# A change to a kernel

A Trainium2 kernel in raw Bass. Each change is traced through the code before it is run; then its result is given, and at the end why.

## The inputs

The reference program's inputs, by name, type and shape:

~~~text
x: float32 [2, 1024, 256]
ctx_1024: float32 [2, 77, 256]
fside_1x16xSxS2_0: float32 [1, 16, 1024, 77]
mask_BxS2_bk0: bool [2, 77]
g_xattn: float32 [4]
g_ffn: float32 [4]
L0_xattn_Wq: float32 [256, 256]
L0_xattn_bq: float32 [256]
L0_xattn_Wk: float32 [256, 256]
L0_xattn_bk: float32 [256]
L0_xattn_Wv: float32 [256, 256]
L0_xattn_bv: float32 [256]
L0_xattn_Wp: float32 [256, 256]
L0_xattn_bp: float32 [256]
L0_ffn_W_fc: float32 [1024, 256]
L0_ffn_b_fc: float32 [1024]
L0_ffn_A_fc: float32 [16, 256]
L0_ffn_B_fc: float32 [1024, 16]
L0_ffn_W_proj: float32 [256, 1024]
L0_ffn_b_proj: float32 [256]
L0_ffn_A_proj: float32 [16, 1024]
L0_ffn_B_proj: float32 [256, 16]
L1_xattn_W_a: float32 [256, 256]
L1_xattn_W_p: float32 [100, 256]
L1_xattn_V_p: float32 [1, 100]
L1_ffn_ln_g: float32 [256]
L1_ffn_ln_b: float32 [256]
L1_ffn_w_qkv_l: float32 [256, 1536]
L1_ffn_w_out_l: float32 [512, 256]
L1_ffn_null_q: float32 [256]
L1_ffn_rt_q: float32 [1, 256]
L1_ffn_rt_kv: float32 [1, 256]
L1_ffn_rms_g: float32 [256]
L1_ffn_w_q_h: float32 [256, 512]
L1_ffn_w_kv_h: float32 [256, 8, 128]
L1_ffn_null_kv: float32 [2, 8, 64]
L1_ffn_w_out_h: float32 [512, 256]
L2_xattn_w_sim: float32 [768]
L2_xattn_b_sim: float32 [1]
L2_xattn_W_qv: float32 [1024, 256]
L2_xattn_b_qv: float32 [256]
L2_ffn_wf: float32 [256, 256]
L2_ffn_uf: float32 [256, 256]
L2_ffn_bf: float32 [256]
L2_ffn_wi: float32 [256, 256]
L2_ffn_ui: float32 [256, 256]
L2_ffn_bi: float32 [256]
L2_ffn_wc: float32 [256, 256]
L2_ffn_uc: float32 [256, 256]
L2_ffn_bc: float32 [256]
L2_ffn_wo: float32 [256, 256]
L2_ffn_uo: float32 [256, 256]
L2_ffn_bo: float32 [256]
L2_ffn_in_c: float32 [256]
L3_xattn_q_w: float32 [256, 256]
L3_xattn_q_b: float32 [256]
L3_xattn_k_w: float32 [256, 256]
L3_xattn_k_b: float32 [256]
L3_xattn_v_w: float32 [256, 256]
L3_xattn_v_b: float32 [256]
L3_xattn_o_w: float32 [256, 256]
L3_xattn_o_b: float32 [256]
L3_ffn_gate_w: float32 [16, 256]
L3_ffn_w1: float32 [16, 256, 128]
L3_ffn_w3: float32 [16, 256, 128]
L3_ffn_w2: float32 [16, 128, 256]
~~~

## The kernel

This version passes the check below. Parts that the changes do not touch are left out, as marked.

~~~python
from contextlib import ExitStack
import numpy as np
import concourse.bass as bass
from concourse import mybir
F32 = mybir.dt.float32
BF16 = mybir.dt.bfloat16
U8 = mybir.dt.uint8
ALU = mybir.AluOpType
ACT = mybir.ActivationFunctionType
AX = mybir.AxisListType
P = 128
B, S, D = 2, 1024, 256
NT = B * S // P
HT = S // P
DC = D // P
SC = 77
H16, HD16 = 16, 16
HPC = P // HD16
F0 = 1024
FC = F0 // P
RANK = 16
WIN, PSZ = 4, 100
H8, DH = 8, 64
HDH = H8 * DH
WINDOW = 64
HC = HDH // P
NQ, NKV = 256, 512
FETCH, SEQ_CAP = 9.0 / 8.0, 2048
NE, TOP, INTER = 16, 4, 128
EPS = 1e-5
NEG = -1e30
MAGIC = 12582912.0
PACKS = {
    "const": [("ident", P), ("headmask", HPC), ("ones", P), ("before", P), ("slots", NKV)],
# ... lines 35 to 41 stand in the diff
    "F": [(n, DC * D) for n in ("wf", "wi", "wc", "wo", "uf", "ui", "uc", "uo")] + [("bias", 3 * DC), ("c0", DC)],
    "G": [("wq", DC * D), ("wk", DC * D), ("wv", DC * D), ("wp", DC * D), ("bq", DC), ("bk", DC)],
    "H": [("gate", DC * NE)],
}
ROWS = {"A": [("bv", D), ("bp", D)], "B": [("bproj", D)], "D": [("rtq", D), ("rtkv", D), ("nullq", D), ("nv", HDH)],
        "E": [("bqv", D), ("bsim", 1)], "F": [("bo", D)], "G": [("bv", D), ("bp", D)]}
LOADS = {"A": 32, "B": 48, "C": 16, "D": 64, "E": 32, "F": 32, "G": 32, "H": 80}
def columns(pack):
    at, out = 0, {}
    for name, n in pack:
        out[name] = (at, at + n)
        at += n
    return out, at
class Chain:
    def __init__(self, eng, sem):
        self.eng, self.sem, self.base, self.k, self.i, self.per = eng, sem, 0, 0, None, 0
    def link(self, ins):
        ins.then_inc(self.sem, 1)
        self.k += 1
        if self.i is None:
            self.eng.wait_ge(self.sem, self.base + self.k)
        else:
            self.eng.wait_ge(self.sem, self.i * self.per + (self.base + self.k))
    def follow(self, ins):
        ins.then_inc(self.sem, 1)
        self.k += 1
        self.eng.wait_ge(self.sem, self.base + self.k - 1)
    def settle(self):
        self.eng.wait_ge(self.sem, self.base + self.k)
    def begin(self, i, per):
        self.base += self.k
        self.i, self.per, self.k = i, per, 0
    def end(self, trips):
        assert self.k == self.per, (self.k, self.per)
        self.base, self.i, self.k = self.base + trips * self.per, None, 0
def nth(i, per, k):
    return i * per + (k + 1)
TOTALS = {
    "xn_ready": {"A": 16, "B": 16, "C": 16, "D": 16, "E": 16, "F": 16, "G": 16, "H": 16},
    "xT_ps": {"A": 8, "B": 8, "C": 8, "D": 16, "E": 8, "F": 8, "G": 8, "H": 8},
    "xT_ready": {"A": 8, "B": 8, "C": 8, "D": 16, "E": 8, "F": 8, "G": 8, "H": 8},
    "x_new": {"A": 16, "B": 16, "C": 16, "D": 16, "E": 16, "F": 16, "G": 16, "H": 16},
    "y_ps": {"A": 16, "B": 16, "C": 16, "D": 16, "E": 16, "F": 8, "G": 16, "H": 16},
    "var": {"A": 1, "B": 1, "C": 1, "Dx": 1, "Dh": 1, "E": 1, "F": 1, "G": 1, "H": 1},
# ... lines 86 to 92 stand in the diff
    "o_ps": {"A": 32, "D": 32, "G": 32},
    "on_ready": {"A": 32, "D": 32, "G": 32},
    "oT_ps": {"A": 16, "D": 32, "G": 16},
    "oT_ready": {"A": 16, "D": 32, "G": 16},
    "a_ready": {"C": 2, "E": 8},
    "aT_ps": {"C": 4, "E": 8},
    "aT_ready": {"C": 4, "E": 8},
    "kv_ps": {"A": 1, "G": 1},
    "kv_ready": {"A": 1, "G": 1},
    "sub_ready": {"A": 32, "G": 32},
}
def done(layer, name):
    total = 0
    for each, count in TOTALS[name].items():
        if each == layer:
            return total
        total += count
def build(nc, ins, out):
    ctx = ExitStack()
    with ctx:
        def sb(name, shape, dt=F32):
            return ctx.enter_context(nc.sbuf_tensor(name, shape, dt))
        sems = {}
        def sem(name):
            if name not in sems:
                sems[name] = ctx.enter_context(nc.semaphore(name))
            return sems[name]
# ... lines 120 to 141 left out
        for name in ("G", "H"):
# ... lines 143 to 148 left out
        packs, pk = {}, {}
        for name, pack in PACKS.items():
            cols, n = columns(pack)
            packs[name] = place[name] if name in place else sb(f"pack_{name}", [P, n])
            pk[name] = {k: packs[name][:, a:b] for k, (a, b) in cols.items()}
# ... lines 154 to 158 left out
        ps = ctx.enter_context(nc.psum_tensor("ps", [P, 8, 512], F32))
        ident = pk["const"]["ident"]
        ones = pk["const"]["ones"]
        def carve(specs, base=work, at=0):
            views = {}
            for name, dims in specs:
                n = int(np.prod(dims))
# ... lines 166 to 185 left out
        A = carve([("xn", (B, D)), ("xnT", (DC, B * P)), ("qT", (DC, B * P)), ("sub", (2, HPC * SC)),
                   ("p", (2, HPC * SC)), ("pT", (2, HPC * P)), ("on", (2, P)), ("oT", (B, D)), ("tmp", (B, D)),
                   ("mx", (2, HPC)), ("den", (2, HPC)), ("em", (NU, HPC)), ("rden", (2, HPC))])
# ... lines 189 to 207 left out
        def heads16_pe(pe, L):
            w = pk[L]
# ... lines 210 to 222 left out
            def turn_x(n):
                for b in range(B):
                    pe.wait_ge(s("xn_ready"), nth(n, B, b) + done(L, "xn_ready"))
                    for c in range(DC):
                        mm = nc.tensor.transpose(ps[:, XT_BANK, c * D + b * P:c * D + (b + 1) * P],
                                                 A["xn"][:, b, c * P:(c + 1) * P], ident)
                mm.then_inc(s("xT_ps"), 1)
            def queries(n):
                pe.wait_ge(s("xT_ready"), nth(n, 1, 0) + done(L, "xT_ready"))
                for co in range(DC):
                    for ci in range(DC):
                        mm = nc.tensor.matmul(ps[:, Q_BANK, co * D:(co + 1) * D],
                                              w["wq"][:, ci * D + co * P:ci * D + (co + 1) * P],
                                              A["xnT"][:, ci, :], start=ci == 0, stop=ci == DC - 1)
                mm.then_inc(s("q_ps"), 1)
            def scores(i, u):
# ... lines 239 to 243 left out
                for k in range(2):
# ... lines 245 to 247 left out
                    if L == "G":
# ... lines 249 to 251 left out
                mm.then_inc(s("s_ps"), 1)
            def pair(i, more):
                def turn_p(u):
# ... lines 255 to 257 left out
                    for h in range(HPC):
                        mm = nc.tensor.transpose(ps[0:SC, PT_BANK + h // 4, h % 4 * P:(h % 4 + 1) * P],
                                                 A["p"][:, u % 2, h * SC:(h + 1) * SC], ident)
# ... lines 261 to 271 left out
                def turn_o(b):
# ... lines 273 to 275 left out
                    for c in range(DC):
                        mm = nc.tensor.transpose(OT_REG[:, c * P:(c + 1) * P], A["on"][:, (2 * b + c) % 2, :], ident)
                    mm.then_inc(s("oT_ps"), 1)
                def project(b):
                    pe.wait_ge(s("oT_ready"), nth(i, B, b) + done(L, "oT_ready"))
                    for c in range(DC):
                        mm = nc.tensor.matmul(Y_REG, A["oT"][:, b, c * P:(c + 1) * P], w["wp"][:, c * D:(c + 1) * D],
# ... lines 283 to 311 left out
        def heads16_act(act, L):
            s = lambda n: sem(n if n in TOTALS else f"{L}_{n}")
            def take_x(n):
                act.wait_ge(s("xT_ps"), nth(n, 1, 0) + done(L, "xT_ps"))
                nc.scalar.copy(A["xnT"], ps[:, XT_BANK, :].rearrange("p (c n) -> p c n", c=DC)).then_inc(s("xT_ready"), 1)
# ... lines 317 to 324 left out
            def pair(i, more):
                def take_pT(u):
# ... lines 327 to 329 left out
                    nc.scalar.copy(A["pT"][0:SC, u % 2, :].rearrange("p (k n) -> p k n", k=2),
                                   ps[0:SC, PT_BANK:PT_BANK + 2, :]).then_inc(s("pT_ready"), 1)
                def take_oT(b):
                    act.wait_ge(s("oT_ps"), nth(i, B, b) + done(L, "oT_ps"))
                    nc.scalar.copy(A["oT"][:, b, :], OT_REG).then_inc(s("oT_ready"), 1)
# ... lines 335 to 359 left out
        def heads16_dve(dve, L):
            link = chain_dve.link
            w = pk[L]
# ... lines 363 to 367 left out
            hm = pk["const"]["headmask"]
            for c in range(DC):
                for b in range(B):
                    link(ve.scalar_tensor_tensor(
                        out=KV["kbd"][:, c, b, :].rearrange("p (h s) -> p h s", h=HPC),
                        in0=ps[:, c, b * SC:(b + 1) * SC].rearrange("p (o s) -> p o s", o=1).to_broadcast([P, HPC, SC]),
                        scalar=w["bk"][:, c:c + 1], in1=hm.rearrange("p (h o) -> p h o", o=1).to_broadcast([P, HPC, SC]),
                        op0=ALU.add, op1=ALU.mult))
            if L == "G":
# ... lines 377 to 379 left out
                link(ve.tensor_scalar(maskrow[:, :, :].rearrange("p b s -> p (b s)"), small[0:1, 8:8 + B * SC], NEG, None, ALU.mult))
                link(ve.memset(onesb[:, :], 1.0))
            link(ve.memset(KV["vaug"][0:SC], 1.0))
            for b in range(B):
# ... lines 384 to 386 left out
                if L == "G":
# ... lines 388 to 404 left out
            def shift(i, j, u):
# ... lines 406 to 408 left out
                dve.wait_ge(s("s_ps"), nth(n, NU, u) + done(L, "s_ps"))
# ... lines 410 to 412 left out
                if L == "G":
# ... lines 414 to 424 left out
                ve.tensor_tensor(quad(A["sub"][:, u % 2, :]), src,
                                 m.rearrange("p (k h o) -> p k h o", k=2, o=1).to_broadcast([P, 2, 4, SC]),
                                 ALU.subtract).then_inc(s("sub_ready"), 1)
            def pair(i, j=None, more=True):
                n = i if j is None else i * 2 + j
                def normalise(u):
# ... lines 431 to 442 left out
                    ve.tensor_tensor(A["on"][:, u % 2, :].rearrange("p (h e) -> p h e", h=HPC), o[:, :, 0:HD16],
                                     A["rden"][:, u % 2, :].rearrange("p (h o) -> p h o", o=1).to_broadcast([P, HPC, HD16]),
                                     ALU.mult).then_inc(s("on_ready"), 1)
                def update(b):
                    dve.wait_ge(s("y_ps"), nth(n, B, b) + done(L, "y_ps"))
                    finish(n + b * HT, Y_REG, rw[L]["bp"], {"A": 0, "G": 3}[L], A["tmp"][:, b, :], s("x_new"))
# ... lines 449 to 505 left out
        def ffn_max_dve(dve):
            dve.wait_ge(sem("B_in"), LOADS["B"])
            for k, name in enumerate(("fc", "proj")):
                nc.vector.tensor_reduce(small[:, 300 + k:301 + k], pk["B"][name], AX.X, ALU.max,
                                        apply_absolute_value=True).then_inc(sem("B_absmax"), 1)
        def ffn_setup_pool(pool):
# ... lines 512 to 520 left out
            for k, name in enumerate(("fc", "proj")):
                w, q = pk["B"][name], quant
# ... lines 523 to 535 left out
        def ffn_setup_dve(dve):
            dve.wait_ge(sem("B_quantised"), 2)
            dve.wait_ge(sem("B_lora"), 1)
            for k, name in enumerate(("fc", "proj")):
                w = pk["B"][name]
# ... lines 541 to 543 left out
        def ffn_pe(pe):
            w, lo = pk["B"], pk["lora"]
# ... lines 546 to 556 left out
            def turn_x(n):
                for b in range(B):
                    pe.wait_ge(sem("xn_ready"), nth(n, B, b) + done("B", "xn_ready"))
                    for c in range(DC):
                        mm = nc.tensor.transpose(ps[:, 0, c * D + b * P:c * D + (b + 1) * P],
                                                 BW["xn"][:, b, c * P:(c + 1) * P], ident)
# ... lines 563 to 581 left out
                    mm.then_inc(sem("y_ps"), 1)
# ... lines 583 to 586 left out
        def ffn_act(act):
            def take_x(n):
                act.wait_ge(sem("xT_ps"), nth(n, 1, 0) + done("B", "xT_ps"))
                nc.scalar.copy(BW["xnT"], ps[:, 0, :].rearrange("p (c n) -> p c n", c=DC)).then_inc(sem("xT_ready"), 1)
            def pair(n, more):
                for f in range(FC):
                    act.wait_ge(sem("B_h_ps"), nth(n, FC // 2, f // 2))
                    nc.scalar.activation(BW["hT"][:, f, :], ps[:, 1 + f // 2, f % 2 * D:(f % 2 + 1) * D], ACT.Gelu,
                                         bias=pk["B"]["bfc"][:, f:f + 1]).then_inc(sem("B_h_ready"), 1)
                if more:
                    take_x(n + 1)
            take_x(0)
            with act.Fori(0, HT - 1) as i:
                pair(i, True)
            pair(HT - 1, False)
        def ffn_dve(dve):
            def normed(n):
                for b in range(B):
                    t = n + b * HT
                    nc.vector.tensor_scalar(BW["xn"][:, b, :], x[:, t, :], mean[:, t, :], rstd[:, t, :],
                                            ALU.subtract, ALU.mult).then_inc(sem("xn_ready"), 1)
            def pair(n, more):
                if more:
                    dve.wait_ge(sem("B_h_ps"), nth(n, FC // 2, 0))
                    normed(n + 1)
                for b in range(B):
                    dve.wait_ge(sem("y_ps"), nth(n, B, b) + done("B", "y_ps"))
                    finish(n + b * HT, ps[:, 5 + b, 0:D], rw["B"]["bproj"], 4, BW["tmp"][:, b, :], sem("x_new"))
            normed(0)
            with dve.Fori(0, HT - 1) as i:
                chain_dve.begin(i, 4)
                pair(i, True)
            chain_dve.end(HT - 1)
            pair(HT - 1, False)
        CG, CN = 2, HT // 2
# ... lines 622 to 634 stand in the diff
                for b in range(B):
                    pe.wait_ge(sem("xn_ready"), n * B + b + 1 + done("C", "xn_ready"))
                    for c in range(DC):
                        mm = nc.tensor.transpose(ps[:, n % 2, c * D + b * P:c * D + (b + 1) * P],
                                                 CW["xn"][:, n % 2, b, c * P:(c + 1) * P], ident)
                mm.then_inc(sem("xT_ps"), 1)
            def project_x(n):
                pe.wait_ge(sem("xT_ready"), n + 1 + done("C", "xT_ready"))
                for c in range(DC):
                    mm = nc.tensor.matmul(ps[0:PSZ, 2, 0:B * P], w["wp"][:, c * PSZ:(c + 1) * PSZ], CW["xnT"][:, n % 2, c, :],
# ... lines 645 to 651 stand in the diff
                for b in range(B):
                    for c in range(DC):
                        mm = nc.tensor.matmul(ps[:, 3 + n % 2, b * SC:(b + 1) * SC], CW["xnT"][:, n % 2, c, b * P:(b + 1) * P],
                                              CW["keys"][:, c, b * SC:(b + 1) * SC], start=c == 0, stop=c == DC - 1)
                pe.wait_ge(sem("C_hid_ready"), n + 1)
                for b in range(B):
                    mm = nc.tensor.matmul(ps[:, 3 + n % 2, B * SC + b:B * SC + b + 1], CW["hidT"][0:PSZ, b * P:(b + 1) * P],
                                          w["vp"][0:PSZ, :], start=True, stop=True)
                mm.then_inc(sem("s_ps"), 1)
            def turn_a(g, r):
                for k in range(4):
                    mm = nc.tensor.transpose(ps[0:SC, (6, 2)[r], k * P:(k + 1) * P],
                                             CW["dist"][:, g, (k % B) * CN + 2 * r + k // B, :], ident)
                mm.then_inc(sem("aT_ps"), 1)
            def weigh(g, r):
                pe.wait_ge(sem("aT_ready"), 2 * g + r + 1 + done("C", "aT_ready"))
                if g:
                    pe.wait_ge(sem("x_new"), 4 * (r + 1) + done("C", "x_new"))
                for k in range(4):
                    nc.tensor.matmul(ps[:, ((5, 7), (0, 1))[r][k // B], k % B * D:(k % B + 1) * D],
                                     CW["aT"][0:SC, r, k * P:(k + 1) * P], ctxN[:, k % B, :],
                                     start=True, stop=True).then_inc(sem("y_ps"), 1)
            turn_x(0)
            for n in range(HT):
                if n + 1 < HT:
                    turn_x(n + 1)
                project_x(n)
            for g in range(CG):
                pe.wait_ge(sem("a_ready"), g + 1 + done("C", "a_ready"))
                turn_a(g, 0)
                turn_a(g, 1)
                weigh(g, 0)
# ... lines 684 to 689 stand in the diff
                nc.scalar.copy(CW["xnT"][:, n % 2], ps[:, n % 2, :].rearrange("p (c n) -> p c n", c=DC)).then_inc(sem("xT_ready"), 1)
            def take_hidden(n):
                act.wait_ge(sem("C_hid_ps"), n + 1)
                nc.scalar.activation(CW["hidT"][0:PSZ, :], ps[0:PSZ, 2, 0:B * P], ACT.Tanh).then_inc(sem("C_hid_ready"), 1)
            def take_z(n):
                act.wait_ge(sem("C_score_taken"), n + 1)
                nc.scalar.activation(CW["ez"][:, n // CN, :, n % CN], ps[:, 3 + n % 2, B * SC:B * SC + B], ACT.Exp,
                                     scale=-1.0).then_inc(sem("C_ez_ready"), 1)
            def gauss(g):
                act.wait_ge(sem("C_d2_ready"), g + 1)
                nc.scalar.activation(CW["dist"][:, g], CW["dist"][:, g], ACT.Exp, scale=-0.5).then_inc(sem("C_gauss_ready"), 1)
            def exps(g):
                act.wait_ge(sem("C_sc_ready"), g + 1)
                nc.scalar.activation(CW["e"][:, g], CW["e"][:, g], ACT.Exp).then_inc(sem("C_e_ready"), 1)
            def take_aT(g, r):
                act.wait_ge(sem("aT_ps"), 2 * g + r + 1 + done("C", "aT_ps"))
                if g:
                    act.wait_ge(sem("y_ps"), 4 * (r + 1) + done("C", "y_ps"))
                nc.scalar.copy(CW["aT"][0:SC, r, :], ps[0:SC, (6, 2)[r], :]).then_inc(sem("aT_ready"), 1)
            take_x(0)
            for n in range(HT):
                if n + 1 < HT:
                    take_x(n + 1)
                take_hidden(n)
                take_z(n)
                if n == 4:
                    gauss(0)
                if n == 5:
                    exps(0)
            gauss(1)
            take_aT(0, 0)
            take_aT(0, 1)
            exps(1)
            take_aT(1, 0)
            take_aT(1, 1)
        def local_dve(dve):
# ... lines 726 to 732 stand in the diff
                for b in range(B):
                    t = n + b * HT
# ... lines 735 to 741 stand in the diff
                ez = CW["ez"][:, g].rearrange("p b n -> p (b n)")
                dve.wait_ge(sem("C_ez_ready"), CN * (g + 1))
                link(ve.tensor_scalar(pos[:, 0, :], ez, 1.0, None, ALU.add))
                link(ve.reciprocal(pos[:, 0, :], pos[:, 0, :]))
                link(ve.tensor_scalar(pos[:, 1, :], pos[:, 0, :], float(SC), None, ALU.mult))
                link(ve.tensor_tensor(CW["dist"][:, g], iota, over_s(pos[:, 1, :]), ALU.subtract))
                ve.tensor_tensor(CW["dist"][:, g], CW["dist"][:, g], CW["dist"][:, g], ALU.mult).then_inc(sem("C_d2_ready"), 1)
                link(ve.tensor_scalar(pos[:, 2, :], pos[:, 1, :], MAGIC, None, ALU.add))
                link(ve.tensor_scalar(pos[:, 2, :], pos[:, 2, :], MAGIC, None, ALU.subtract))
                link(ve.tensor_tensor(pos[:, 3, :], pos[:, 2, :], pos[:, 1, :], ALU.is_gt))
                link(ve.tensor_tensor(pos[:, 2, :], pos[:, 2, :], pos[:, 3, :], ALU.subtract))
                link(ve.tensor_tensor(CW["step"], edge, over_s(pos[:, 2, :], SC + 1), ALU.subtract))
                link(ve.tensor_scalar(CW["step"], CW["step"], 0.0, float(WIN), ALU.max, ALU.min))
                link(ve.tensor_tensor(CW["count"], CW["step"][:, :, 1:SC + 1], CW["step"][:, :, 0:SC], ALU.subtract))
            def shifted(g):
                e = CW["e"][:, g]
                link(ve.tensor_scalar(e, CW["count"], 0.0, NEG, ALU.is_equal, ALU.mult))
                link(ve.tensor_tensor(e, e, CW["score"][:, g].rearrange("p b n s -> p (b n) s"), ALU.add))
                link(ve.tensor_reduce(pos[:, 4, :], e, AX.X, ALU.max))
                ve.tensor_tensor(e, e, over_s(pos[:, 4, :]), ALU.subtract).then_inc(sem("C_sc_ready"), 1)
            def weights(g):
                e, a = CW["e"][:, g], CW["dist"][:, g]
                dve.wait_ge(sem("C_e_ready"), g + 1)
                link(ve.tensor_tensor(e, e, CW["count"], ALU.mult))
                link(ve.tensor_reduce(pos[:, 4, :], e, AX.X, ALU.add))
                link(ve.reciprocal(pos[:, 4, :], pos[:, 4, :]))
                dve.wait_ge(sem("C_gauss_ready"), g + 1)
                link(ve.tensor_tensor(a, a, e, ALU.mult))
                ve.tensor_tensor(a, a, over_s(pos[:, 4, :]), ALU.mult).then_inc(sem("a_ready"), 1)
            def update(g, r):
                for k in range(4):
                    t = g * CN + 2 * r + k // B + k % B * HT
                    if k % B == 0:
                        dve.wait_ge(sem("y_ps"), (2 * g + r) * 4 + k + B + done("C", "y_ps"))
# ... lines 776 to 781 stand in the diff
                take_score(n)
                if n + 2 < HT:
                    normed(n + 2)
                if n == 3:
                    counts(0)
                if n == 4:
                    shifted(0)
            counts(1)
            update(0, 0)
            shifted(1)
            update(0, 1)
            weights(1)
            update(1, 0)
            update(1, 1)
        EW = carve([("xn", (B, D)), ("xnT", (DC, B * P)), ("hqT", (DC, B * P)), ("ehT", (DC, B * P)), ("p", (B, SC)),
                    ("aT", (B * P,)), ("RT", (DC, B * SC)), ("simrow", (B * SC,)), ("sim", (NT, SC)), ("mx", (NT, 1)),
                    ("wgt", (NT,)), ("m", (2, B)), ("hc", (DC, B)), ("sum", (2, B, 1)), ("w14", (B, DC, D)), ("tmp", (B, D))])
        def sim_pe(pe):
            w = pk["E"]
            pe.wait_ge(sem("E_in"), LOADS["E"])
            pe.wait_ge(sem("E_setup"), 1)
            for c in range(DC):
                mm = nc.tensor.matmul(ps[0:1, 7, 0:B * SC], w["w2"][:, c:c + 1], ctxT[:, c, :], start=c == 0, stop=c == DC - 1)
            mm.then_inc(sem("E_row_ps"), 1)
            pe.wait_ge(sem("E_row_ready"), 1)
            def turn_x(n):
                for b in range(B):
                    pe.wait_ge(sem("xn_ready"), nth(n, B, b) + done("E", "xn_ready"))
                    for c in range(DC):
                        mm = nc.tensor.transpose(ps[:, 0, c * D + b * P:c * D + (b + 1) * P],
                                                 EW["xn"][:, b, c * P:(c + 1) * P], ident)
                mm.then_inc(sem("xT_ps"), 1)
            def similarity(n):
                pe.wait_ge(sem("xT_ready"), nth(n, 1, 0) + done("E", "xT_ready"))
                for b in range(B):
# ... lines 817 to 819 left out
                    nc.tensor.matmul(ps[:, 1 + b, 0:SC], ones[0:1, :], EW["simrow"][0:1, b * SC:(b + 1) * SC],
                                     start=False, stop=True).then_inc(sem("s_ps"), 1)
# ... lines 822 to 838 left out
            with pe.Fori(0, HT) as i:
                for b in range(B):
                    pe.wait_ge(sem("E_h_back"), nth(i, B, b))
                    for c in range(DC):
                        mm = nc.tensor.transpose(ps[:, 0, c * D + b * P:c * D + (b + 1) * P],
                                                 EW["xn"][:, b, c * P:(c + 1) * P], ident)
                mm.then_inc(sem("E_xT2_ps"), 1)
                pe.wait_ge(sem("a_ready"), nth(i, 1, 0) + done("E", "a_ready"))
                for b in range(B):
                    mm = nc.tensor.transpose(ps[0:SC, 1, b * P:(b + 1) * P], EW["p"][:, b, :], ident)
                mm.then_inc(sem("aT_ps"), 1)
                pe.wait_ge(sem("aT_ready"), nth(i, 1, 0) + done("E", "aT_ready"))
                for c in range(DC):
                    for b in range(B):
                        mm = nc.tensor.matmul(ps[:, 2, c * D + b * P:c * D + (b + 1) * P], ctxN[:, b, c * P:(c + 1) * P],
                                              EW["aT"][0:SC, b * P:(b + 1) * P], start=True, stop=True)
                mm.then_inc(sem("E_hq_ps"), 1)
                pe.wait_ge(sem("E_xT2_ready"), nth(i, 1, 0))
                pe.wait_ge(sem("x_new"), nth(i, B, B - 1) - B + done("E", "x_new"))
# ... lines 858 to 872 left out
                    mm.then_inc(sem("y_ps"), 1)
        def sim_pool(pool):
            with pool.Fori(0, HT) as i:
                for b in range(B):
                    pool.wait_ge(sem("xn_ready"), nth(i, B, b) + done("E", "xn_ready"))
# ... lines 878 to 890 left out
        def sim_act(act):
            with act.Fori(0, HT) as i:
                act.wait_ge(sem("xT_ps"), nth(i, 1, 0) + done("E", "xT_ps"))
                nc.scalar.copy(EW["xnT"], ps[:, 0, :].rearrange("p (c n) -> p c n", c=DC)).then_inc(sem("xT_ready"), 1)
# ... lines 895 to 897 left out
            with act.Fori(0, HT) as i:
# ... lines 899 to 903 left out
                nc.scalar.copy(EW["xnT"], ps[:, 0, :].rearrange("p (c n) -> p c n", c=DC)).then_inc(sem("E_xT2_ready"), 1)
                act.wait_ge(sem("aT_ps"), nth(i, 1, 0) + done("E", "aT_ps"))
                nc.scalar.copy(EW["aT"][0:SC, :], ps[0:SC, 1, 0:B * P]).then_inc(sem("aT_ready"), 1)
                act.wait_ge(sem("E_hq_ps"), nth(i, 1, 0))
                nc.scalar.copy(EW["hqT"], ps[:, 2, :].rearrange("p (c n) -> p c n", c=DC)).then_inc(sem("E_hq_ready"), 1)
        def sim_dve(dve):
            link, ve = chain_dve.link, nc.vector
            w = pk["E"]
            dve.wait_ge(sem("E_in"), LOADS["E"])
# ... lines 913 to 917 left out
            ve.tensor_scalar(EW["simrow"][0:1, :], ps[0:1, 7, 0:B * SC], rw["E"]["bsim"][0:1, :], None,
                             ALU.add).then_inc(sem("E_row_ready"), 1)
            norm_dve(dve, "E")
# ... lines 921 to 925 left out
            def pair(i, more):
                if more:
                    dve.wait_ge(sem("xT_ps"), nth(i, 1, 0) + done("E", "xT_ps"))
                    dve.wait_ge(sem("E_h_kept"), nth(i, B, B - 1))
                    normed(i + 1)
                for b in range(B):
                    t = i + b * HT
                    dve.wait_ge(sem("s_ps"), nth(i, B, b) + done("E", "s_ps"))
# ... lines 934 to 946 left out
            ve.tensor_tensor(wgt, mx, EW["m"][:, 1, :].rearrange("p (b o) -> p b o", o=1).to_broadcast([P, B, HT]),
# ... lines 948 to 952 left out
            link(ve.tensor_tensor(EW["hc"], ps[:, 3, 0:DC * B].rearrange("p (c b) -> p c b", c=DC),
                                  EW["m"][:, 0, :].rearrange("p (o b) -> p o b", o=1).to_broadcast([P, DC, B]), ALU.mult))
# ... lines 955 to 960 left out
            def weights(n):
                for b in range(B):
                    dve.wait_ge(sem("p_ready"), nth(n, B, b) + done("E", "p_ready"))
# ... lines 964 to 967 left out
            def update(i, more):
# ... lines 969 to 972 left out
                for b in range(B):
                    dve.wait_ge(sem("y_ps"), nth(i, B, b) + done("E", "y_ps"))
                    finish(i + b * HT, ps[:, 5 + b, 0:D], rw["E"]["bqv"], 2, EW["tmp"][:, b, :], sem("x_new"))
# ... lines 976 to 984 left out
        def rnn_pe(pe):
            w = pk["F"]
            pe.wait_ge(sem("F_in"), LOADS["F"])
            pe.wait_ge(sem("x_new"), NT + done("E", "x_new"))
            for g in range(3):
                for co in range(DC):
                    for ci in range(DC):
                        mm = nc.tensor.matmul(ps[:, 7, g * DC + co:g * DC + co + 1],
                                              w["u" + "fic"[g]][:, ci * D + co * P:ci * D + (co + 1) * P],
                                              w["c0"][:, ci:ci + 1], start=ci == 0, stop=ci == DC - 1)
            mm.then_inc(sem("F_u0_ps"), 1)
            def turn_x(n):
                for b in range(B):
                    pe.wait_ge(sem("xn_ready"), nth(n, B, b) + done("F", "xn_ready"))
                    for c in range(DC):
                        mm = nc.tensor.transpose(ps[:, 0, c * D + b * P:c * D + (b + 1) * P],
                                                 GW["xn"][:, b, c * P:(c + 1) * P], ident)
                mm.then_inc(sem("xT_ps"), 1)
            def gate_part(b, g, kind, v):
                for co in range(DC):
                    for ci in range(DC):
                        mm = nc.tensor.matmul(ps[:, 1 + 3 * b + g, co * P:(co + 1) * P],
                                              w[kind + "fic"[g]][:, ci * D + co * P:ci * D + (co + 1) * P], v[:, ci, :],
                                              start=kind == "w" and co == 0 and ci == 0,
# ... lines 1009 to 1030 left out
                mm.then_inc(sem("y_ps"), 1)
# ... lines 1032 to 1035 left out
        def rnn_act(act):
            def take_x(n):
                act.wait_ge(sem("xT_ps"), nth(n, 1, 0) + done("F", "xT_ps"))
                nc.scalar.copy(GW["xnT"], ps[:, 0, :].rearrange("p (c n) -> p c n", c=DC)).then_inc(sem("xT_ready"), 1)
            def pair(i, more):
                for b in range(B):
                    for g in range(3):
                        act.wait_ge(sem("F_z_ps"), nth(i, B * 3, b * 3 + g))
                        for co in range(DC):
                            a = nc.scalar.activation(GW[GATES[g]][:, co, :], ps[:, 1 + 3 * b + g, co * P:(co + 1) * P],
                                                     ACT.Tanh, bias=GW["bias"][:, b, g * DC + co:g * DC + co + 1],
# ... lines 1047 to 1049 left out
                    act.wait_ge(sem("y_ps"), nth(i, 1, 0) + done("F", "y_ps"))
# ... lines 1051 to 1057 left out
        def rnn_dve(dve):
            link, ve = chain_dve.link, nc.vector
            w = pk["F"]
# ... lines 1061 to 1073 left out
            def pair(i, more):
# ... lines 1075 to 1093 left out
                dve.wait_ge(sem("y_ps"), nth(i, 1, 0) + done("F", "y_ps"))
                ve.tensor_tensor(GW["y"], ps[:, 7, :].rearrange("p (b d) -> p b d", b=B),
                                 rw["F"]["bo"].rearrange("p (o d) -> p o d", o=1).to_broadcast([P, B, D]),
# ... lines 1097 to 1108 left out
        RT = carve([("s", (NG, HT)), ("u", (NG, HT)), ("y", (NG, HT + 1)), ("e", (NG, HT + 1)), ("sc", (NG, HT)), ("n", (NG, HT)),
                    ("tie", (NG, HT)), ("sure", (NG, HT)), ("sel", (NG, HT)), ("pos", (NG, HT)), ("one", (NG, HT)),
# ... lines 1111 to 1113 left out
        pos_cols = RT["pos"].rearrange("p g (t o) -> p (g t) o", o=1)
        flat32 = lambda v: v.rearrange("p g t -> p (g t)")
        def over_t(v):
            return v.rearrange("p (g o) -> p g o", o=1).to_broadcast([P, NG, HT])
# ... lines 1118 to 1127 left out
        def light_dve(dve):
            link, ve = chain_dve.link, nc.vector
            w, r = pk["D"], rw["D"]
# ... lines 1131 to 1154 left out
            with dve.Fori(0, B) as b:
# ... lines 1156 to 1172 left out
                def row_max(n, u):
                    dve.wait_ge(sem("s_ps"), nth(n, 2, u) + done("D", "s_ps"))
# ... lines 1175 to 1180 left out
                def normalise(n, u):
# ... lines 1182 to 1184 left out
                    ve.tensor_tensor(LW["on"][:, u, :].rearrange("p (h e) -> p h e", h=4),
                                     ps[:, 7, 0:D].rearrange("p (h e) -> p h e", h=4),
                                     LW["rs"][:, u, :].rearrange("p (h o) -> p h o", o=1).to_broadcast([P, 4, DH]),
                                     ALU.mult).then_inc(sem("on_ready"), 1)
                def update(n):
                    dve.wait_ge(sem("y_ps"), nth(n, 1, 0) + done("D", "y_ps"))
# ... lines 1191 to 1207 left out
        def light_act(act):
            w = pk["D"]
            with act.Fori(0, B) as b:
# ... lines 1211 to 1221 left out
                for m in range(HC * 3):
                    act.wait_ge(sem("D_k_ps"), nth(b, HC * 3, m))
                    nc.scalar.copy(LB["kT"][:, m // 3, m % 3 * (SPAN // 3):(m % 3 + 1) * (SPAN // 3)],
# ... lines 1225 to 1239 left out
                def take_oT(n, u):
                    act.wait_ge(sem("oT_ps"), nth(n, 2, u) + done("D", "oT_ps"))
                    nc.scalar.copy(LW["oT"][:, u, :], ps[:, 7, 0:D]).then_inc(sem("oT_ready"), 1)
# ... lines 1243 to 1257 left out
        def light_pe(pe):
            w = pk["D"]
            pe.wait_ge(sem("D_in"), LOADS["D"])
            pe.wait_ge(sem("D_zeros"), 1)
            with pe.Fori(0, B) as b:
                with pe.Fori(0, HT // 2) as i2:
                    for j in range(2):
                        n = b * HT + i2 * 2 + j
                        pe.wait_ge(sem("xn_ready"), n + 1 + done("D", "xn_ready"))
                        for c in range(DC):
                            mm = nc.tensor.transpose(ps[:, j, c * P:(c + 1) * P], LW["xn"][:, j, c * P:(c + 1) * P], ident)
# ... lines 1269 to 1295 left out
                def scores(n, i, u):
# ... lines 1297 to 1308 left out
                    mm.then_inc(sem("s_ps"), 1)
                def turn_p(n, u):
# ... lines 1311 to 1313 left out
                    for h in range(4):
                        for k in range(2):
                            m = 2 * h + k
                            mm = nc.tensor.transpose(ps[:, 5 + m // 4, m % 4 * P:(m % 4 + 1) * P],
                                                     LW["p"][:, u, h, k * P:(k + 1) * P], ident)
# ... lines 1319 to 1330 left out
                def turn_o(n, u):
                    pe.wait_ge(sem("on_ready"), nth(n, 2, u) + done("D", "on_ready"))
                    for c in range(2):
                        mm = nc.tensor.transpose(ps[:, 7, c * P:(c + 1) * P], LW["on"][:, u, c * P:(c + 1) * P], ident)
# ... lines 1335 to 1342 left out
                    mm.then_inc(sem("y_ps"), 1)
# ... lines 1344 to 1367 left out
        def route_dve(dve):
            link, ve = chain_dve.link, nc.vector
            s, u, y, e = RT["s"], RT["u"], RT["y"], RT["e"]
            for r, k in enumerate((NQ, NKV)):
                logk = float(np.log(np.float32(min(k * FETCH, SEQ_CAP))))
                link(ve.memset(RT["k"][:, r * B:(r + 1) * B], float(k)))
                link(ve.memset(RT["a"][:, r * B:(r + 1) * B], float(np.log(np.float32(S)) - np.float32(logk))))
# ... lines 1375 to 1377 left out
            with dve.Fori(0, SPELLS) as i:
# ... lines 1379 to 1384 left out
                for k in range(SPELL):
                    if k == 0:
                        link(ve.tensor_tensor(u, e[:, :, 0:HT], over_t(e[:, :, HT]), ALU.min))
                    else:
                        for r in range(2):
                            g = slice(r * B, (r + 1) * B)
                            link(ve.scalar_tensor_tensor(
                                out=u[:, g], in0=ps[:, 0, g].rearrange("p (g o) -> p g o", o=1).to_broadcast([P, B, HT]),
# ... lines 1393 to 1429 left out
            link(ve.scalar_tensor_tensor(out=flat32(RT["pos"]), in0=ps[:, 2, 0:NG * HT], scalar=1.0, in1=flat32(RT["sel"]),
                                         op0=ALU.add, op1=ALU.mult))
            link(ve.tensor_scalar(RT["pos"], RT["pos"], -1.0, None, ALU.add))
# ... lines 1433 to 1457 left out
        def route_pe(pe):
# ... lines 1459 to 1463 left out
            nc.tensor.transpose(ps[0:NG * HT, 0, 0:P], flat32(RT["sc"]), ident).then_inc(sem("D_scT_ps"), 1)
            def prefix(v, bank):
                out_ = ps[:, bank, 0:NG * HT].rearrange("p (g t) -> p g t", g=NG)
                nc.tensor.matmul(out_, pk["const"]["before"], v, start=True, stop=False, skip_group_check=True)
# ... lines 1468 to 1482 left out
        def heavy_dve(dve):
            link, ve = chain_dve.link, nc.vector
            w, r = pk["D"], rw["D"]
            link(ve.tensor_copy(RT["rmsg"], w["rmsg"]))
            slots = pk["const"]["slots"]
            with dve.Fori(0, B) as b:
# ... lines 1489 to 1509 left out
                for qc in range(QC):
# ... lines 1511 to 1535 left out
                    wide = lambda v: v.rearrange("p (h o) -> p h o", o=1).to_broadcast([P, H8, DH])
# ... lines 1537 to 1553 left out
        def heavy_act(act):
            with act.Fori(0, B) as b:
# ... lines 1556 to 1566 left out
                for m in range(4):
                    act.wait_ge(sem("D_selT_ps"), nth(b, 4, m))
                    nc.scalar.copy(HWK["selT"][:, m // 2, m % 2 * 512:(m % 2 + 1) * 512], ps[:, 4 + m, :]
                                   ).then_inc(sem("D_selT"), 1)
                for qc in range(QC):
# ... lines 1572 to 1581 left out
                    nc.scalar.copy(HWK["oT"], ps[:, 5, :].rearrange("p (c n) -> p c n", c=HC)).then_inc(sem("D_ohT"), 1)
        def heavy_pe(pe):
            w = pk["D"]
            with pe.Fori(0, B) as b:
# ... lines 1586 to 1598 left out
                for m in range(QC + KC):
# ... lines 1600 to 1602 left out
                    for c in range(DC):
                        mm = nc.tensor.transpose(ps[:, 6 + m % 2, c * P:(c + 1) * P], HWK["xg"][:, m % 2, c * P:(c + 1) * P], ident)
# ... lines 1605 to 1622 left out
                for m in range(4):
                    pe.wait_ge(sem("D_qh"), nth(b, HC, m))
                    for t in range(4):
                        mm = nc.tensor.transpose(ps[:, 4 + m, t * P:(t + 1) * P],
                                                 HB["selq"][:, m % 2 * 4 + t, m // 2 * P:(m // 2 + 1) * P], ident)
# ... lines 1628 to 1630 left out
                for qc in range(QC):
# ... lines 1632 to 1642 left out
                    def turn_p(h):
# ... lines 1644 to 1646 left out
                        for k in range(KC):
                            mm = nc.tensor.transpose(ps[:, 2 + h % 2, k * P:(k + 1) * P], HWK["p"][:, h % 2, k * P:(k + 1) * P], ident)
# ... lines 1649 to 1665 left out
                    for c in range(HC):
                        mm = nc.tensor.transpose(ps[:, 5, c * P:(c + 1) * P], HWK["o"][:, c * P:(c + 1) * P], ident)
# ... lines 1668 to 1692 left out
        def moe_pe(pe):
            w = pk["H"]
            pe.wait_ge(sem("H_in"), LOADS["H"])
            with pe.Fori(0, HT) as i:
                for b in range(B):
                    pe.wait_ge(sem("xn_ready"), nth(i, B, b) + done("H", "xn_ready"))
                    for c in range(DC):
                        mm = nc.tensor.transpose(ps[:, 0, c * D + b * P:c * D + (b + 1) * P],
                                                 MW["xn"][:, b, c * P:(c + 1) * P], ident)
# ... lines 1702 to 1714 left out
            with pe.Fori(0, NBLK) as i:
# ... lines 1716 to 1737 left out
                for t in range(4):
                    for c in range(DC):
                        mm = nc.tensor.transpose(ps[:, t, c * P:(c + 1) * P], MW["accT"][:, c, t * P:(t + 1) * P], ident)
                    mm.then_inc(sem("y_ps"), 1)
                pe.wait_ge(sem("x_new"), nth(i, 4, 3) + done("H", "x_new"))
        def moe_act(act):
            with act.Fori(0, HT) as i:
                act.wait_ge(sem("xT_ps"), nth(i, 1, 0) + done("H", "xT_ps"))
                nc.scalar.copy(xnT_all[:, :, :, bass.ds(i * P, P)],
                               ps[:, 0, :].rearrange("p (c b n) -> p c b n", c=DC, b=B)).then_inc(sem("H_xT_all"), 1)
                nc.scalar.copy(MW["xnT"], ps[:, 0, :].rearrange("p (c n) -> p c n", c=DC)).then_inc(sem("xT_ready"), 1)
            act.wait_ge(sem("H_lsub"), 1)
            nc.scalar.activation(MW["pr"], MW["pr"], ACT.Exp).then_inc(sem("H_exp"), 1)
            with act.Fori(0, NBLK) as i:
# ... lines 1752 to 1755 left out
                for c in range(DC):
                    nc.scalar.copy(MW["accT"][:, c, :], ps[:, 6 + c, :]).then_inc(sem("H_accT"), 1)
        def moe_dve(dve):
# ... lines 1759 to 1770 left out
            per_t = lambda v: v.rearrange("p (t o) -> p t o", o=1).to_broadcast([P, NT, NE])
# ... lines 1772 to 1795 left out
            link(ve.tensor_copy(identb, ident))
# ... lines 1797 to 1816 left out
                    dve.wait_ge(sem("y_ps"), nth(i, 4, t) + done("H", "y_ps"))
# ... lines 1818 to 1829 left out
        def _(sp):
# ... lines 1831 to 1843 left out
            for name in ("A", "B", "lora", "C", "D", "E", "F"):
# ... lines 1845 to 1849 left out
            load("G")
# ... lines 1851 to 1862 left out
        def _(act):
# ... lines 1864 to 1869 left out
            norm_act(act, "C")
# ... lines 1871 to 1876 left out
            norm_act(act, "E")
# ... lines 1878 to 1880 left out
            norm_act(act, "G")
            heads16_act(act, "G")
# ... lines 1883 to 1885 left out
        def _(pe):
# ... lines 1887 to 1895 left out
            heads16_pe(pe, "G")
            moe_pe(pe)
        @block.vector
        def _(dve):
            nonlocal chain_dve
            chain_dve = Chain(dve, sem("dve_chain"))
# ... lines 1902 to 1914 left out
            norm_dve(dve, "C")
            local_dve(dve)
            dve.wait_ge(sem("x_new"), NT + done("C", "x_new"))
# ... lines 1918 to 1924 left out
            dve.wait_ge(sem("x_new"), NT + done("E", "x_new"))
            rnn_dve(dve)
            dve.wait_ge(sem("x_new"), NT + done("F", "x_new"))
            norm_dve(dve, "G")
            heads16_dve(dve, "G")
            dve.wait_ge(sem("x_new"), NT + done("G", "x_new"))
            norm_dve(dve, "H")
            moe_dve(dve)
def chunked(w):
    k = w.shape[0] // P
    return w.reshape(k, P, -1).transpose(1, 0, 2).reshape(P, -1)
def kernel(**inputs):
    import ml_dtypes
    import concourse.bacc as bacc
    from concourse.bass_utils import run_bass_kernel_spmd
    v = {k: np.asarray(a) for k, a in inputs.items()}
    a, f = "L0_xattn_", "L0_ffn_"
    packs = {
        "const": [np.eye(P, dtype=np.float32), np.kron(np.eye(HPC), np.ones((HD16, 1))).astype(np.float32),
                  np.ones((P, P), np.float32), np.triu(np.ones((P, P), np.float32), 1),
                  np.broadcast_to(np.arange(NKV, dtype=np.float32), (P, NKV))],
        "pack_A": [chunked(v[a + "Wq"].T), chunked(v[a + "Wk"].T), chunked(v[a + "Wv"].T), chunked(v[a + "Wp"].T),
                   chunked(v[a + "bq"][:, None]), chunked(v[a + "bk"][:, None])],
        "pack_B": [chunked(v[f + "W_fc"].T), chunked(v[f + "W_proj"].T), chunked(v[f + "b_fc"][:, None])],
        "pack_lora": [v[f + "A_fc"], v[f + "B_fc"].T, v[f + "A_proj"], v[f + "B_proj"].T],
        "pack_G": [chunked(v["L3_xattn_" + n + "_w"].T) for n in "qkvo"]
                  + [chunked(v["L3_xattn_" + n + "_b"][:, None]) for n in "qk"],
    }
    wkv = v["L1_ffn_w_kv_h"]
    null_k = np.zeros((HDH, H8), np.float32)
# ... lines 1955 to 1964 stand in the diff
                   chunked(v["L1_ffn_rms_g"][:, None]), chunked(null_k)],
        "pack_E": [chunked(v["L2_xattn_W_qv"])] + [chunked(w[:, None]) for w in np.split(v["L2_xattn_w_sim"], 3)],
        "pack_F": [chunked(v["L2_ffn_" + n].T) for n in ("wf", "wi", "wc", "wo", "uf", "ui", "uc", "uo")]
                  + [chunked(v["L2_ffn_" + n][:, None]) for n in ("bf", "bi", "bc", "in_c")],
        "pack_H": [chunked(v["L3_ffn_gate_w"].T)],
    }
    rows = {
        "rows_D": [v["L1_ffn_rt_q"][0], v["L1_ffn_rt_kv"][0], v["L1_ffn_null_q"], v["L1_ffn_null_kv"][1].reshape(-1)],
        "rows_E": [v["L2_xattn_b_qv"], v["L2_xattn_b_sim"]],
        "rows_F": [v["L2_ffn_bo"]],
        "rows_A": [v[a + "bv"], v[a + "bp"]],
        "rows_B": [v[f + "b_proj"]],
        "rows_G": [v["L3_xattn_v_b"], v["L3_xattn_o_b"]],
    }
    arrays = {k: np.concatenate(p, axis=1) for k, p in packs.items()}
    arrays |= {k: np.concatenate(p) for k, p in rows.items()}
    ctx = v["ctx_1024"]
    masked = np.zeros((B, HT, 2 * P), bool)
    masked[0, :, 3 * WINDOW:] = masked[1, :, :WINDOW] = masked[:, 0, :WINDOW] = masked[:, -1, 3 * WINDOW:] = True
    experts = lambda w: w.reshape(NE, DC, P, INTER).transpose(2, 0, 1, 3)
    arrays |= {
        "x": v["x"], "gates": np.concatenate([v["g_xattn"], v["g_ffn"]]), "ctx": ctx,
        "ctxT": ctx.transpose(2, 0, 1).reshape(DC, P, B * SC).transpose(1, 0, 2),
        "mask": v["mask_BxS2_bk0"], "maskT": v["mask_BxS2_bk0"].T,
        "fside": v["fside_1x16xSxS2_0"],
        "maskR": np.where(masked, NEG, 0.0).astype(ml_dtypes.bfloat16),
        "maskL": np.kron(np.eye(B), np.ones((1, WINDOW))).astype(ml_dtypes.bfloat16),
        "esel": np.tile(np.kron(np.eye(NE), np.ones((1, P))), (3, 1)).astype(ml_dtypes.bfloat16).reshape(3 * NE, NE, P),
# ... lines 1993 to 1995 left out
    arrays = {f"in_{k}": np.ascontiguousarray(a) for k, a in arrays.items()}
    ins = {k[3:]: nc.dram_tensor(k, a.shape, mybir.dt.from_np(a.dtype), kind="ExternalInput").ap()
# ... lines 1998 to 2001 left out
~~~

## The check

Each version is built for the chip and then run in the instruction-level simulator with its race detector on. The run must end, and the outputs must be finite and agree with the reference within bounds. A version can fail by a data race, a semaphore race, a deadlock, NaN or inf, wrong values, a read of memory that it has not written, or a refusal by the build. The simulator fills memory that was never written with NaN and refuses most reads of bytes that still belong to an earlier tile.

## Change 1, to the kernel above

~~~diff
--- before.py
+++ after.py
@@ -35,7 +35,7 @@
     "A": [("wq", DC * D), ("wk", DC * D), ("wv", DC * D), ("wp", DC * D), ("bq", DC), ("bk", DC)],
     "B": [("fc", DC * F0), ("proj", FC * D), ("bfc", FC)],
     "lora": [("afc", D), ("bfcT", F0), ("aproj", F0), ("bprojT", D)],
-    "C": [("wp", DC * PSZ), ("wa", DC * D), ("vp", 1), ("iota", SC), ("edge", SC + 1)],
+    "C": [("wp", DC * PSZ), ("wa", DC * D), ("vp", 1), ("iota", SC), ("woff", WIN)],
     "D": [("wqkv", DC * 3 * HDH), ("wout", HC * D), ("wqh", DC * HDH), ("wkh", DC * HDH), ("wvh", DC * HDH),
           ("wouth", HC * D), ("lng", DC), ("lnb", DC), ("rmsg", DC), ("nk", HC * H8)],
     "E": [("wqv", 4 * DC * D), ("w1", DC), ("w2", DC), ("w3", DC)],
@@ -86,7 +86,7 @@
     "std": {"A": 1, "B": 1, "C": 1, "Dx": 1, "Dh": 1, "E": 1, "F": 1, "G": 1, "H": 1},
     "q_ps": {"A": 8, "D": 16, "G": 8},
     "q_ready": {"A": 8, "D": 16, "G": 8},
-    "s_ps": {"A": 32, "C": 9, "D": 32, "E": 16, "G": 32},
+    "s_ps": {"A": 32, "C": 10, "D": 32, "E": 16, "G": 32},
     "p_ready": {"A": 32, "D": 32, "E": 16, "G": 32},
     "pT_ps": {"A": 32, "D": 32, "G": 32},
     "pT_ready": {"A": 32, "D": 32, "G": 32},
@@ -622,13 +622,20 @@
         CT = B * CN
         CW = carve([("xn", (2, B, D)), ("xnT", (2, DC, B * P)), ("hidT", (B * P,)), ("keys", (DC, B * SC)), ("score", (CG, B, CN, SC)),
                     ("step", (CT, SC + 1)), ("count", (CT, SC)), ("e", (CG, CT, SC)), ("dist", (CG, CT, SC)), ("aT", (2, 4 * P)),
-                    ("ez", (CG, B, CN)), ("pos", (5, CT))])
+                    ("ez", (CG, B, CN)), ("pos", (5, CT)), ("edge", (SC + 1,))])
+        CW["waT"] = CW["aT"].rearrange("p a b -> p (a b)")[:, 0:DC * D].rearrange("p (c n) -> p c n", c=DC)
         def local_pe(pe):
             w = pk["C"]
             pe.wait_ge(sem("C_in"), LOADS["C"])
             for co in range(DC):
                 for qi in range(DC):
-                    mm = nc.tensor.matmul(ps[:, 7, co * B * SC:(co + 1) * B * SC], w["wa"][:, qi * D + co * P:qi * D + (co + 1) * P],
+                    mm = nc.tensor.transpose(ps[:, 5, qi * D + co * P:qi * D + (co + 1) * P],
+                                             w["wa"][:, co * D + qi * P:co * D + (qi + 1) * P], ident)
+            mm.then_inc(sem("s_ps"), 1)
+            pe.wait_ge(sem("C_keys_ready"), 1)
+            for co in range(DC):
+                for qi in range(DC):
+                    mm = nc.tensor.matmul(ps[:, 7, co * B * SC:(co + 1) * B * SC], CW["waT"][:, qi, co * P:(co + 1) * P],
                                           ctxT[:, qi, :], start=qi == 0, stop=qi == DC - 1)
             mm.then_inc(sem("s_ps"), 1)
             def turn_x(n):
@@ -645,7 +652,7 @@
                                           start=c == 0, stop=c == DC - 1)
                 mm.then_inc(sem("C_hid_ps"), 1)
                 if n == 0:
-                    pe.wait_ge(sem("C_keys_ready"), 1)
+                    pe.wait_ge(sem("C_keys_ready"), 2)
                 if n >= 2:
                     pe.wait_ge(sem("C_score_taken"), n - 1)
                     pe.wait_ge(sem("C_ez_ready"), n - 1)
@@ -684,6 +691,8 @@
                 weigh(g, 1)
         def local_act(act):
             act.wait_ge(sem("s_ps"), 1 + done("C", "s_ps"))
+            nc.scalar.copy(CW["waT"], ps[:, 5, :].rearrange("p (c n) -> p c n", c=DC)).then_inc(sem("C_keys_ready"), 1)
+            act.wait_ge(sem("s_ps"), 2 + done("C", "s_ps"))
             nc.scalar.copy(CW["keys"], ps[:, 7, 0:DC * B * SC].rearrange("p (c n) -> p c n", c=DC)).then_inc(sem("C_keys_ready"), 1)
             def take_x(n):
                 act.wait_ge(sem("xT_ps"), n + 1 + done("C", "xT_ps"))
@@ -726,7 +735,7 @@
             link, ve = chain_dve.link, nc.vector
             pos = CW["pos"]
             iota = pk["C"]["iota"].rearrange("p (o s) -> p o s", o=1).to_broadcast([P, CT, SC])
-            edge = pk["C"]["edge"].rearrange("p (o s) -> p o s", o=1).to_broadcast([P, CT, SC + 1])
+            edge = CW["edge"].rearrange("p (o s) -> p o s", o=1).to_broadcast([P, CT, SC + 1])
             over_s = lambda v, n=SC: v.rearrange("p (t o) -> p t o", o=1).to_broadcast([P, CT, n])
             dve.wait_ge(sem("C_in"), LOADS["C"])
             def normed(n):
@@ -735,7 +744,7 @@
                     ve.tensor_scalar(CW["xn"][:, n % 2, b, :], x[:, t, :], mean[:, t, :], rstd[:, t, :],
                                      ALU.subtract, ALU.mult).then_inc(sem("xn_ready"), 1)
             def take_score(n):
-                dve.wait_ge(sem("s_ps"), n + 2 + done("C", "s_ps"))
+                dve.wait_ge(sem("s_ps"), n + 3 + done("C", "s_ps"))
                 ve.tensor_copy(CW["score"][:, n // CN, :, n % CN, :],
                                ps[:, 3 + n % 2, 0:B * SC].rearrange("p (b s) -> p b s", b=B)).then_inc(sem("C_score_taken"), 1)
             def counts(g):
@@ -776,6 +785,9 @@
                     finish(t, ps[:, ((5, 7), (0, 1))[r][k // B], k % B * D:(k % B + 1) * D], None, 1, None, sem("x_new"))
             normed(0)
             normed(1)
+            link(ve.memset(CW["edge"][:, 0:1], NEG))
+            link(ve.tensor_scalar(CW["edge"][:, 1:SC], pk["C"]["iota"][:, 0:SC - 1], 3.0, None, ALU.add))
+            link(ve.memset(CW["edge"][:, SC:SC + 1], -NEG))
             for n in range(HT):
                 if n == 6:
                     weights(0)
@@ -1955,10 +1967,10 @@
     for h in range(H8):
         null_k[h * DH:(h + 1) * DH, h] = v["L1_ffn_null_kv"][0, h]
     packs |= {
-        "pack_C": [chunked(v["L1_xattn_W_p"].T), chunked(v["L1_xattn_W_a"].T),
+        "pack_C": [chunked(v["L1_xattn_W_p"].T), chunked(v["L1_xattn_W_a"]),
                    np.concatenate([v["L1_xattn_V_p"][0], np.zeros(P - PSZ, np.float32)])[:, None],
                    np.broadcast_to(np.arange(SC, dtype=np.float32), (P, SC)),
-                   np.broadcast_to(np.concatenate([[-1e9], np.arange(SC - 1) + 3.0, [1e9]]).astype(np.float32), (P, SC + 1))],
+                   np.broadcast_to(np.arange(WIN, dtype=np.float32) - 2, (P, WIN))],
         "pack_D": [chunked(v["L1_ffn_w_qkv_l"]), chunked(v["L1_ffn_w_out_l"]), chunked(v["L1_ffn_w_q_h"]),
                    chunked(wkv[:, :, :DH].reshape(D, HDH)), chunked(wkv[:, :, DH:].reshape(D, HDH)),
                    chunked(v["L1_ffn_w_out_h"]), chunked(v["L1_ffn_ln_g"][:, None]), chunked(v["L1_ffn_ln_b"][:, None]),
~~~

### Trace

1. The hunks in diff order:
- `PACKS["C"]`: `edge` (78 columns) becomes `woff` (4 columns).
- `TOTALS["s_ps"]["C"]`: 9 becomes 10.
- `CW`: gains `edge` (78 floats) at its end, and `CW["waT"]` is a view over `CW["aT"]`.
- `local_pe`: four transposes into PSUM bank 5, an `s_ps` increment, a wait on `C_keys_ready` 1, then the key matmuls into bank 7 from `waT`.
- `project_x`/score part: the `n == 0` wait becomes `C_keys_ready` 2.
- `local_act`: a copy of bank 5 to `waT`, then a wait for a second `s_ps`.
- `local_dve`: `edge` is read from `CW`; `take_score` waits for `n + 3`; two memsets and a `tensor_scalar` build `edge`.
- Host: `W_a` is packed without `.T`, and `woff` replaces the edge row.

2. Are the transposed blocks the right ones? New pack: `wa[p, k*D+n] = W_a[k*128+p, n]`. The transpose of `w["wa"][:, co*D+qi*P:...]` puts W_a[co*128+m, qi*128+p] at partition p, column `qi*D+co*P+m`. The old pack held W_a.T[qi*128+p, co*128+m] there, the same number. For co=0, qi=1 the source is columns 128..255 and the target 256..383; for co=1, qi=1 both are 384..511. Four blocks fill 512 fp32, one 2 KiB bank. The view `waT[:, qi, co*P:(co+1)*P]` reads the same positions. Values agree.

3. Do the semaphore counts agree? `s_ps` in C: transposes 1, keys 2, then one per tile for eight tiles, total 10, as in `TOTALS`. `take_score(0)` waits for 3, `take_score(3)` for 6, `take_score(7)` for 10: each the increment of its own tile. ACT waits for 1, copies, waits for 2, copies. `C_keys_ready` goes 1 then 2, both from ACT; PE waits for 1 before reading `waT` and for 2 before the first score matmul. PE waits on ACT's first copy, which waits only on PE's transposes, so no cycle arises inside these lines. Counts close.

4. Who else uses `waT`'s bytes? `aT` is 2 x 512 floats; `waT` is its first 512. The next writer is `take_aT(0, 0)` on ACT. ACT has already waited for `s_ps` 2, attached to the last key matmul, and by the Trainium skill's TensorE page matmuls complete in program order, so all reads of `waT` are over. As for layer B's use of the shared work space, `norm_act(act, "C")` stands in the ACT block; its body is left out. The keys copy to the same work area already depends on it, and `waT` is written just before that copy. Nothing printed shows a fault here.

5. Is `edge` equal to the old row, and written before use? Column 0 is -1e30, columns 1..76 are iota[0..75]+3 = 3..78, column 77 is 1e30. The old ends were -1e9 and 1e9. After subtracting a position between 0 and 77 and clamping to 0..4, both ends give 0 and 4 either way. Writes at columns 0, 1..76 and 77 leave no gap. Each is a `link`, whose wait follows the increment on DVE, and `counts(0)` comes at n == 3. The input `iota` lies behind the `C_in` wait. These links are outside any `Fori`, so no `begin`/`end` count is touched. The 78 floats of growth are 312 bytes; the size of `work` is left out.

6. What was in bank 5 before the transposes? In layer B, `ffn_dve` runs `finish(n + b * HT, ps[:, 5 + b, 0:D], ...)`, so bank 5 holds B's projection for b=0 and bank 6 that for b=1. The old code's first C write went to bank 7, which no printed line of layer B touches (banks 0, 1 to 4, 5 and 6). Its next writes, `turn_x(0)` into bank 0, stand behind `xn_ready`, which DVE raises in C after normalisation. So the old first write needed no wait on layer B's `finish` reads. The moved one does.

7. Is there a wait that orders the bank 5 write after DVE's last read? At the end of B, n = 7: PE increments `y_ps` for b=0 after the matmuls into bank 5, does b=1 into bank 6, increments again, and reaches `local_pe`. Its only waits before the transposes are `pe.wait_ge(sem("C_in"), LOADS["C"])`, a DMA count of 16. DVE waits for `y_ps`, then reads columns 0..255 of bank 5 in `finish(7, ...)` and raises `x_new`. PE does not wait on that `x_new` in any printed line between. In steady state a later projection would need such a wait for the previous tile, but the last tile has no successor in B. For contrast, `rnn_pe` has `pe.wait_ge(sem("x_new"), NT + done("E", "x_new"))` before its first matmul; `local_pe` has no counterpart.

8. Could `C_in` supply the order? `C` is in the loop `for name in ("A", "B", "lora", "C", "D", "E", "F")`; the loop's body is left out, and no printed line ties the load of C to the end of B. The lines between layers in the PE block are left out too; an `x_new` wait there would close the gap, but none is shown. The key matmuls to bank 7 never needed one.

9. What follows on the machine? Transposes at `qi=0` write columns 0..255 of bank 5, exactly the bytes `finish` reads as y. PE has only the b=1 projection to run between its `y_ps` increment for b=0 and these writes. The Trainium skill's PSUM page says that hardware does not arbitrate between TensorE and VectorE on one bank and quadrant, and that the software must guard by semaphore. PE write against DVE read is unordered, whichever comes first in time.

10. Remaining place: the later bank 5 user `weigh(0, 0)` is behind `aT_ready`, far after ACT's copy out of bank 5, so that is ordered. `woff` is loaded and not read in printed lines.

11. Weighing: arithmetic, counts, aliasing of `waT` and the new `edge` all close. The one gap is the transposes into bank 5 against layer B's last `finish` on DVE, with no printed semaphore between them. A race detector that goes by ordering should report that before any output is compared; left-out PE lines or the left-out body of the load loop could still prevent it. The forecast is a data race on PSUM bank 5.

Verdict before the run: it fails with a data race (chance of passing: 13 in 100).

### Result

The version failed with a data race.

~~~text
PsumBankConflict: PSUM bank conflict (core 0): DVE READ(ps) and the earlier PE WRITE(ps) both use PSUM bank 5, partitions 0-31, and nothing orders them: the earlier instruction is PE instruction #1015 and engine DVE is only synchronized with PE instructions through #1004.
Prior Instruction I-1583 :  PE Matmult out=[dt.float32@ps_set+2688:[[4096, 128], [1, 128]]] in=[dt.float32@pack_const_set:[[904, 128], [1, 128]], dt.float32@pack_C_set+456:[[794, 128], [1, 128]]] start_tensor_calc=True stop_tensor_calc=True is_transpose=True tile_size=(128, 128) tile_position=(0, 0) 
Current Instruction I-4337 : DVE TensorTensor wait:S[y_ps]>=31 out=[dt.float32@work_set+3072:[[9216, 128], [1, 256]]] in=[dt.float32@ps_set+2560:[[4096, 128], [1, 256]], dt.float32@rows_B_set:[[256, 128], [1, 256]]] op=AluOpType.add  update:S[dve_chain]++1
~~~

## Trying a fix

Step 7 found this: the earlier write, `ps_set+2688`, is the `co=1, qi=0` transpose in bank 5, and the `y_ps>=31` instruction is DVE's b=0 `finish` read at `+2560`. PE must wait for layer B's last `x_new` before those transposes; `done("C", "x_new")` is that count, 32.

~~~diff
--- before.py
+++ after.py
@@ -628,4 +628,5 @@
             w = pk["C"]
             pe.wait_ge(sem("C_in"), LOADS["C"])
+            pe.wait_ge(sem("x_new"), done("C", "x_new"))
             for co in range(DC):
                 for qi in range(DC):
~~~

The wait puts all bank 5 transposes behind the reads in layer B's `finish` calls, and through `s_ps` it also orders ACT's write of `waT`. It adds no increment. C's own `x_new` increments follow PE's later `y_ps`, so no cycle or early count appears. The carved space ends at 8706 of `work`'s 9216 floats. What remains is the left-out norm code, whose scratch could overlap `waT` or `edge`; that is likely harmless. Chance of passing: 90 in 100.

The patched version passed the check.

The run confirms that the `x_new` wait orders bank 5, and the check reported no second fault; the version was not run on a chip. The patch cures the fault and keeps the whole change. It orders slightly more than bank 5 needs: PE also waits for the last b = 1 update, which reads bank 6, where a count of 31 would cover bank 5. The forecast's word on norm scratch guessed at left-out lines. No other printed place needs mending.

## Why change 1 failed

The PSUM page of the Trainium skill gives the rule: guard PSUM by bank and quadrant with a semaphore, because the hardware does not arbitrate between TensorE and VectorE. The passing kernel put its first C write into bank 7, which no printed line of layer B uses. Its first printed bank 5 write in C stood behind `aT_ready`. The change writes bank 5 first, with no wait that orders it after layer B's last `finish` on that bank. A chip could give wrong results too (not run): an early transpose also overwrites the columns still to be read.

The trace in hindsight. The forecast was right. Step 7 decided it, with steps 6 and 9. Steps 7 and 8 rested on left-out PE lines and the left-out load loop; the message settles both, since neither orders the pair. Step 4's protection of the work area rested on the left-out `norm_act` body. The patched version's pass does not test that alone, since its wait also orders ACT's copy to `waT` through `s_ps`. Step 5 left the size open: the message gives a `work` row of 9216 floats, and `CW` with `edge` sums to 8706, which fits, since `carve` starts at 0 by default.

To carry over. When a change adds a TensorE write at the start of a layer, find the last accesses by other engines to that PSUM bank and quadrant, and the wait, direct or through another engine, that orders PE after them. A wait on a weight load does so only if the load itself is ordered after those accesses.
